# A change to a kernel

A Trainium2 kernel in raw Bass. Each change is traced through the code before it is run; then its result is given, and at the end why.

## The inputs

From the reference program:

~~~python
kernel_name = 'mk_vit_tower_cls_d4_tok_img768_r4_22caa5'
~~~

The reference program's inputs, by name, type and shape:

~~~text
x: float32 [64, 3, 84, 84]
cls_tok: float32 [1, 1, 192]
L0_tok_conv_w: float32 [192, 3, 16, 16]
L0_tok_conv_b: float32 [192]
L0_tok_pos_table: float32 [1024, 192]
L0_attn_qA: float32 [192, 48]
L0_attn_qB: float32 [48, 192]
L0_attn_kA: float32 [192, 48]
L0_attn_kB: float32 [48, 192]
L0_attn_vA: float32 [192, 48]
L0_attn_vB: float32 [48, 192]
L0_attn_o_w: float32 [192, 192]
L0_ffn_gate_w: float32 [192, 32]
L0_ffn_gate_b: float32 [32]
L0_ffn_w1: float32 [32, 192, 768]
L0_ffn_b1: float32 [32, 768]
L0_ffn_w2: float32 [32, 768, 192]
L0_ffn_b2: float32 [32, 192]
L1_attn_qkv_w: float32 [2304, 192]
L1_attn_proj_w: float32 [192, 768]
L1_attn_proj_b: float32 [192]
L1_attn_tab_kv: float32 [30, 64]
L1_attn_tab_kh: float32 [30, 64]
L1_attn_tab_vv: float32 [30, 64]
L1_attn_tab_vh: float32 [30, 64]
L1_ffn_Wg: float32 [192, 8]
L1_ffn_W1: float32 [8, 192, 768]
L1_ffn_b1: float32 [8, 768]
L1_ffn_W2: float32 [8, 768, 192]
L1_ffn_b2: float32 [8, 192]
L2_attn_qkv_w: float32 [576, 192]
L2_attn_proj_w: float32 [192, 192]
L2_attn_proj_b: float32 [192]
L2_attn_rand_matrix: float32 [12, 16, 32]
L2_ffn_ln1_g: float32 [192]
L2_ffn_ln1_b: float32 [192]
L2_ffn_in_w: float32 [576, 192]
L2_ffn_in_b: float32 [576]
L2_ffn_out_w: float32 [192, 192]
L2_ffn_out_b: float32 [192]
L2_ffn_mlp_w1: float32 [192, 768]
L2_ffn_mlp_b1: float32 [768]
L2_ffn_mlp_w2: float32 [768, 192]
L2_ffn_mlp_b2: float32 [192]
L2_ffn_ln2_g: float32 [192]
L2_ffn_ln2_b: float32 [192]
L2_ffn_gate_w: float32 [4, 192]
L2_ffn_gate_b: float32 [4]
L2_ffn_exp_w1: float32 [4, 192, 768]
L2_ffn_exp_b1: float32 [4, 768]
L2_ffn_exp_w2: float32 [4, 768, 192]
L2_ffn_exp_b2: float32 [4, 192]
L3_attn_Wq: float32 [192, 192]
L3_attn_bq: float32 [192]
L3_attn_Wk: float32 [192, 192]
L3_attn_bk: float32 [192]
L3_attn_Wv: float32 [192, 192]
L3_attn_bv: float32 [192]
L3_attn_Wo: float32 [192, 192]
L3_attn_bo: float32 [192]
L3_ffn_g1: float32 [192]
L3_ffn_b1: float32 [192]
L3_ffn_g2: float32 [192]
L3_ffn_b2: float32 [192]
L3_ffn_Wr: float32 [192]
L3_ffn_br: float32 []
L3_ffn_Wq: float32 [192, 192]
L3_ffn_bq: float32 [192]
L3_ffn_Wk: float32 [192, 192]
L3_ffn_bk: float32 [192]
L3_ffn_Wv: float32 [192, 192]
L3_ffn_bv: float32 [192]
L3_ffn_Wo: float32 [192, 192]
L3_ffn_bo: float32 [192]
L3_ffn_Wm: float32 [192, 192]
L3_ffn_bm: float32 [192]
L3_ffn_W1: float32 [192, 768]
L3_ffn_bf1: float32 [768]
L3_ffn_W2: float32 [768, 192]
L3_ffn_bf2: float32 [192]
~~~

## The kernel

This version passes the check below. Parts that the changes do not touch are left out, as marked.

~~~python
import numpy as np
import concourse.bass as bass
from concourse import mybir
from contextlib import ExitStack
F32 = mybir.dt.float32
F32R = mybir.dt.float32r
I32 = mybir.dt.int32
ALU = mybir.AluOpType
ACT = mybir.ActivationFunctionType
AX = mybir.AxisListType
D = 192
DA = 128
DB = D - DA
IMG, SLOT = 64, 26
SIDE = 5
TOK = IMG * SLOT
TILES = TOK // 128
# ... lines 18 to 28 left out
        self.sem, self.at = sem, at
class Attention:
    def __init__(self, dram, kind, H, d, G, qk, qcol, vcol, C, dve_steps, scale=1.0, bias=None, vb=None, ob=None,
                 no=2, R=96, NC=2, low_rank=False, mix=False):
        self.dram, self.kind, self.H, self.d, self.G = dram, kind, H, d, G
        self.qk, self.qcol, self.vcol, self.C, self.dve_steps = qk, qcol, vcol, C, dve_steps
        self.scale, self.bias, self.vb, self.ob, self.no = scale, bias, vb, ob, no
        self.no_q = 4 if kind == "performer" else NC
        self.R, self.NC, self.HCH, self.low_rank, self.mix = R, NC, H // NC, low_rank, mix
class Columns:
    def __init__(self, spec):
        self.at, self.n = {}, 0
# ... lines 41 to 48 left out
SHAPE_COLS = Columns([("ident", 128), ("head16", 6), ("head32", 3), ("head64", 2), ("cos", SLOT), ("sin", SLOT),
# ... lines 50 to 61 left out
def vit_tower(nc, a, out, stop=99):
# ... lines 63 to 65 left out
    def pb(name):
        return ctx.enter_context(nc.psum_tensor(name, [128, 512], F32))
    signals = {}
    def signal(name, start=START):
        signals[name] = Signal(ctx.enter_context(nc.semaphore(name)), start)
        return signals[name]
    with ctx:
        h_tok = sb("h_tok", [128, TILES, D])
        y_tok = sb("y_tok", [128, TILES, D])
        n_tok = sb("n_tok", [128, TILES, D])
# ... lines 76 to 92 left out
        AW, NARROW, MIXED_END = 5760, 2304, 3584
# ... lines 94 to 118 left out
        at = ExitStack()
        wp_hi = sb("wp_hi", [128, AW], F32R, at)
        wp_lo = sb("wp_lo", [128, AW], F32R, at)
        xs = sb("xs", [128, 3, 2, 128], F32R, at)
# ... lines 123 to 125 left out
        wp_raw = sb("wp_raw", [128, AW], scope=rw)
        low = sb("low", [48, 3 * 256 + 5 * D], scope=rw)
        rw.close()
        q_t = sb("q_t", [128, 4 * 424], scope=at)
        k_t = sb("k_t", [128, 4, 416], scope=at)
        k_x = sb("k_x", [128, 12 * 416], scope=at)
        v_x = sb("v_x", [128, 2 * 1536 + 128], scope=at)
        z_t = [sb(f"z_t{j}", [128, 12, SLOT], scope=at) for j in range(2)]
        p_t = [sb(f"p_t{j}", [128, 12, 32], scope=at) for j in range(2)]
# ... lines 135 to 140 left out
        rel_a = sb("rel_a", [128, 12, 32], scope=at)
        at.close()
        bank = [pb(f"bank{j}") for j in range(8)]
# ... lines 144 to 152 left out
        phases = []
        def base(**adds):
            b = {k: signals[k].at for k in adds}
            for k, v in adds.items():
                signals[k].at += v
            return b
# ... lines 159 to 180 left out
        def conv_phase():
            b = base(job_full=TILES, job_used=TILES)
            def tensor(pe):
                pe.wait_ge(s["conv_in"].sem, 32)
                PC = PIX // 128
                def product(t, c):
                    nc.tensor.matmul(bank[t % 8][:, 0:D], pix[:, c, 128 * t:128 * t + 128], conv_w[:, c, :],
                                     start=c == 0, stop=False)
                def bias(t):
                    nc.tensor.matmul(bank[t % 8][:, 0:D], conv_row[0:1, 128 * t:128 * t + 128],
                                     conv_row[0:1, TOK:TOK + D], start=False, stop=True)\
                        .then_inc(s["job_full"].sem, 1)
                for c in range(PC):
                    pe.wait_ge(pix_in[c], 16)
                    for t in range(8):
                        product(t, c)
                for t in range(8):
                    bias(t)
                for t in range(8, TILES):
                    pe.wait_ge(s["job_used"].sem, b["job_used"] + t - 7)
                    for c in range(PC):
                        product(t, c)
                    bias(t)
            def vector(dve):
                dve.wait_ge(s["consts_in"].sem, 16 * CONSTS)
                for t in range(TILES):
                    dve.wait_ge(s["job_full"].sem, b["job_full"] + t + 1)
                    nc.vector.tensor_tensor(h_tok[:, t, :], bank[t % 8][:, 0:D], tok0[:, t, :],
                                            ALU.add).then_inc(s["job_used"].sem, 1)
            phases.append(dict(tensor=tensor, vector=vector))
        def norm_phase(src, dst, *others):
            b = base(dve_step=2 * TILES + 2, act_step=1, scale_full=1)
            ON_DVE = 7
            def vector(dve):
                for t in range(TILES):
                    nc.vector.bn_stats(stats[:, t, :], src[:, t, :]).then_inc(s["dve_step"].sem, 1)
                for t in range(TILES):
                    dve.wait_ge(s["dve_step"].sem, b["dve_step"] + t + 1)
                    nc.vector.bn_aggr(mv[:, t, :], stats[:, t, :]).then_inc(s["dve_step"].sem, 1)
                dve.wait_ge(s["dve_step"].sem, b["dve_step"] + 2 * TILES)
                nc.vector.tensor_scalar(rstd[:, 0, :], mv[:, :, 1], LN_EPS, None,
                                        ALU.add).then_inc(s["dve_step"].sem, 1)
                dve.wait_ge(s["act_step"].sem, b["act_step"] + 1)
                nc.vector.reciprocal(rstd[:, 2, :], rstd[:, 1, :]).then_inc(s["dve_step"].sem, 1)
                dve.wait_ge(s["dve_step"].sem, b["dve_step"] + 2 * TILES + 2)
                nc.vector.scalar_tensor_tensor(rstd[:, 3, :], mv[:, :, 0], -1.0, rstd[:, 2, :], ALU.mult,
                                               ALU.mult).then_inc(s["scale_full"].sem, 1)
                for t in range(ON_DVE):
                    nc.vector.tensor_scalar(dst[:, t, :], src[:, t, :], mv[:, t, 0:1], rstd[:, 2, t:t + 1],
                                            ALU.subtract, ALU.mult)
            def scalar(act):
                preload(ACT.Sqrt)
                act.wait_ge(s["dve_step"].sem, b["dve_step"] + 2 * TILES + 1)
                nc.scalar.activation(rstd[:, 1, :], rstd[:, 0, :], ACT.Sqrt).then_inc(s["act_step"].sem, 1)
                act.wait_ge(s["scale_full"].sem, b["scale_full"] + 1)
                for t in range(ON_DVE, TILES):
                    nc.scalar.activation(dst[:, t, :], src[:, t, :], ACT.Identity, bias=rstd[:, 3, t:t + 1],
                                         scale=rstd[:, 2, t:t + 1])
            phases.append(beside(dict(vector=vector, scalar=scalar), *others))
        def transpose_b(o, x):
            ident = shp[:, SHAPE_COLS["ident"]]
# ... lines 242 to 254 stand in the diff
                    for j in range(n):
                        y = src[:, t0 + j, :]
                        nc.tensor.transpose(pa[:, 128 * j:128 * j + 128], y[:, 0:DA], ident)
                        ins = transpose_b(pbk[:, 128 * j:128 * j + 128], y)
                    ins.then_inc(s["t_full"].sem, 1)
            def scalar(act):
                def root(i):
                    t0, n = TBLK[i]
                    act.wait_ge(s["dve_step"].sem, b["dve_step"] + 2 * (t0 + n) + i + 1)
                    nc.scalar.activation(rstd[:, 1, t0:t0 + n], rstd[:, 0, t0:t0 + n], ACT.Sqrt)\
                        .then_inc(s["root"].sem, 1)
                def normalise(i):
                    t0, n = TBLK[i]
                    act.wait_ge(s["scale_full"].sem, b["scale_full"] + i + 1)
                    for t in range(t0, t0 + n):
                        ins = nc.scalar.activation(src[:, t, :], norm_of[:, t, :], ACT.Identity,
                                                   bias=rstd[:, 3, t:t + 1], scale=rstd[:, 2, t:t + 1])
                    ins.then_inc(s["normed"].sem, 1)
                def high(i):
                    t0, n = TBLK[i]
                    act.wait_ge(s["t_full"].sem, b["t_full"] + i + 1)
                    for part in range(2):
                        src_p = banks(i, n)[part]
                        c = slice(128 * t0, 128 * (t0 + n))
                        for o in ((feat[:, part, c],) if ln else ((xa_hi, xb)[part][:, c],)):
                            if ln:
                                g = DATA_COLS.lo(ln) + part
                                ins = nc.scalar.activation(o, src_p, ACT.Identity, bias=dat[:, g + 2:g + 3],
                                                           scale=dat[:, g:g + 1])
                            else:
                                ins = nc.scalar.activation(o, src_p, ACT.Identity)
                    ins.then_inc(s["hi_full"].sem, 1)
                if norm_of is not None:
                    preload(ACT.Sqrt)
                    root(0)
# ... lines 290 to 295 stand in the diff
                    normalise(2)
                    normalise(3)
                else:
                    high(0)
                for i in range(1, 4):
                    high(i)
            def vector(dve):
                def statistics(i):
                    t0, n = TBLK[i]
                    first = b["dve_step"] + 2 * t0 + i
                    for t in range(t0, t0 + n):
                        nc.vector.bn_stats(stats[:, t, :], norm_of[:, t, :]).then_inc(s["dve_step"].sem, 1)
# ... lines 308 to 331 left out
                for i, (t0, n) in enumerate(TBLK):
# ... lines 333 to 341 left out
                    nc.vector.tensor_tensor(xb[64:128, c], vb, xb[64:128, c].bitcast(F32), ALU.subtract)\
                        .then_inc(s["lo_full"].sem, 1)
# ... lines 344 to 347 left out
        def five(o, wh, wl, xh, xl, xbt, w_first, start=True, stop=True):
            parts = [(wh[0], xh), (wh[0], xl), (wl[0], xh), (wh[1], xbt), (wl[1], xbt)]
# ... lines 350 to 353 left out
        def gates(E, g_col, gb_col, kind):
# ... lines 355 to 360 left out
            def logits(pe):
                pe.wait_ge(s["dve_step"].sem, b["dve_step"] + 2)
                NJ = TOK // 4
                for j in range(4):
                    c = slice(NJ * j, NJ * (j + 1))
                    five(bank[j][0:E, 0:NJ], [gw_hi[:, 0, 0:E], gw_hi[:, 1, 0:E]],
                         [gw_lo[:, 0, 0:E], gw_lo[:, 1, 0:E]], xa_hi[:, c], xa_lo[:, c], xb[:, c], True)\
                        .then_inc(s["job_full"].sem, 1)
                pe.wait_ge(s["job_used"].sem, b["job_used"] + 4)
# ... lines 370 to 377 left out
                ins.then_inc(s["job_full"].sem, 1)
            def turn(pe):
                pe.wait_ge(s["job_full"].sem, b["job_full"] + 6)
# ... lines 381 to 386 left out
            def exponents(act):
                NJ = TOK // 4
                for j in range(4):
                    act.wait_ge(s["job_full"].sem, b["job_full"] + j + 1)
                    nc.scalar.activation(gate_t[0:E, NJ * j:NJ * (j + 1)], bank[j][0:E, 0:NJ], ACT.Identity)\
                        .then_inc(s["job_used"].sem, 1)
# ... lines 393 to 397 left out
            def keep_turned(act):
                for t in range(TILES):
                    act.wait_ge(s["t_full"].sem, b["t_full"] + t + 1)
                    nc.scalar.activation(gate_t[0:E, 128 * t:128 * t + 128], bank[1 + t % 3][0:E, 0:128],
                                         ACT.Identity).then_inc(s["t_used"].sem, 1)
            def vector(dve):
# ... lines 404 to 408 left out
                dve.wait_ge(s["job_full"].sem, b["job_full"] + 5)
# ... lines 410 to 412 left out
                def first_of(eq_src, target, dst):
                    order = shp[:, SHAPE_COLS["order8"]][:, 0:E].unsqueeze(1).to_broadcast(n3)
# ... lines 415 to 453 left out
                dve.sem_inc(s["job_full"].sem, 1)
            return dict(tensor=(logits, turn), scalar=(exponents, keep_turned), vector=vector)
        def expert_weights(E, dram, after):
            b = base(w_split=4 * E, w_in0=16 * ((E + 1) // 2), w_in1=16 * (E // 2))
            def sync(sp):
                sp.wait_ge(s[after[0]].sem, after[1])
                for e in range(min(E, 2)):
                    sp.dma_start(raw[e][:, :], dram[e]).then_inc((s["w_in0"], s["w_in1"])[e].sem, 16)
            def gpsimd(pool):
                split_weights(pool, b, 0, 0, 0)
            return dict(sync=sync), dict(gpsimd=gpsimd), b
        def split_weights(pool, b, e, j, i, before_low=None):
# ... lines 466 to 475 left out
            nc.gpsimd.tensor_tensor(w1_lo[j][:, :, :], r1, w1_hi[j][:, :, :].bitcast(F32),
                                    ALU.subtract).then_inc(s["w_split"].sem, 1)
            pool.wait_ge(s["w_split"].sem, b["w_split"] + 4 * e + 2)
            nc.gpsimd.tensor_tensor(w2[j][:, :, D:2 * D], r2, w2[j][:, :, 0:D].bitcast(F32),
                                    ALU.subtract).then_inc(s["w_split"].sem, 1)
        def experts_phase(E, dram, b1_col, b2_col, res, func, weights, gating=None):
# ... lines 482 to 495 left out
            def sync(sp):
                if E > 2:
                    with sp.Fori(0, E // 2 - 1) as i:
                        for j in range(2):
                            sp.wait_ge(s["w_split"].sem, b["w_split"] + 4 * (2 * i + j + 1))
                            sp.dma_start(raw[j][:, :], dram[bass.ds(2 * i + j + 2, 1)]
                                         .rearrange("o p n -> p (o n)")).then_inc(w_in[j].sem, 16)
            def gpsimd(pool):
                def next_weights(e, j, i):
                    pool.wait_ge(s["h_split"].sem, b["h_split"] + 24 * e + 12)
                    def before_low():
                        pool.wait_ge(s["h_split"].sem, b["h_split"] + 24 * e + 24)
                        hold(pool)
                    split_weights(pool, b, e + 1, j, i, before_low)
                if E > 1:
                    next_weights(0, 1, 0)
                    with pool.Fori(0, E // 2 - 1) as i:
                        for j in range(2):
                            next_weights(2 * i + 1 + j, j, i + 1)
# ... lines 515 to 584 left out
            def vector(dve):
# ... lines 586 to 592 left out
                def split(e, j, k):
# ... lines 594 to 599 left out
                    for m in range(HC):
# ... lines 601 to 606 left out
                        nc.vector.tensor_tensor(hid_lo[k % 2][:, m, 0:w], h,
                                                hid_hi[k % 2][:, m, 0:w].bitcast(F32),
                                                ALU.subtract).then_inc(s["h_split"].sem, 1)
# ... lines 610 to 632 left out
        def quantise_phase(x):
# ... lines 634 to 637 left out
            def tensor(pe):
                pe.wait_ge(s["dve_step"].sem, b["dve_step"] + 1)
                nc.tensor.transpose(bank[0][0:1, 0:128], top, shp[:, SHAPE_COLS["ident"]])\
                    .then_inc(s["t_full"].sem, 1)
                pe.wait_ge(s["dve_step"].sem, b["dve_step"] + 4)
                nc.tensor.matmul(bank[1][:, 0:1], row[0:1, ROW_COLS["ones"]], one[0:1, :], start=True, stop=True)\
                    .then_inc(s["job_full"].sem, 1)
            def vector(dve):
                link = chain(dve, s["dve_step"], [b["dve_step"]])
                link(nc.vector.tensor_reduce(top, v, AX.X, ALU.max, apply_absolute_value=True))
                dve.wait_ge(s["t_full"].sem, b["t_full"] + 1)
                link(nc.vector.tensor_reduce(one[0:1, :], bank[0][0:1, 0:128], AX.X, ALU.max))
                link(nc.vector.tensor_scalar(one[0:1, :], one[0:1, :], 1.0 / 127.0, None, ALU.mult))
                link(nc.vector.tensor_scalar(one[0:1, :], one[0:1, :], 1e-8, None, ALU.max))
                dve.wait_ge(s["job_full"].sem, b["job_full"] + 1)
                link(nc.vector.tensor_copy(sc, bank[1][:, 0:1]))
                link(nc.vector.reciprocal(inv, sc))
                magic = 1.5 * 2.0 ** 23
                link(nc.vector.tensor_scalar(q, v, inv, magic, ALU.mult, ALU.add))
                link(nc.vector.tensor_scalar(q, q, magic, 127.0, ALU.subtract, ALU.min))
                link(nc.vector.tensor_scalar(q, q, -128.0, sc, ALU.max, ALU.mult))
                link(nc.vector.tensor_tensor(q, q, v, ALU.subtract))
                nc.vector.tensor_tensor(v, v, q, ALU.add)
            phases.append(dict(tensor=tensor, vector=vector))
        def route_phase():
# ... lines 663 to 674 left out
            def sync(sp):
                sp.wait_ge(s["phase_done"].sem, 3 * ROUTE[0])
                sp.dma_start(k_x[0:IMG, 1800:1800 + SLOT * SLOT], a["earlier"]).then_inc(s["bridge"].sem, 16)
                sp.wait_ge(s["job_used"].sem, b["job_used"] + 4)
                sp.dma_start(turn_d[0:1, :], s_row).then_inc(s["bridge"].sem, 16)
                sp.wait_ge(s["bridge"].sem, b["bridge"] + 32)
                sp.dma_start(s26, by_image(0)).then_inc(s["bridge"].sem, 16)
                sp.wait_ge(s["dve_step"].sem, b["dve_step"] + 9)
                sp.dma_start(by_image(1), w26).then_inc(s["bridge"].sem, 16)
                sp.dma_start(by_image(2), m26).then_inc(s["bridge"].sem, 16)
                sp.wait_ge(s["bridge"].sem, b["bridge"] + 80)
                sp.dma_start(w_row, turn_d[1:2, :]).then_inc(s["bridge"].sem, 16)
                sp.dma_start(m_row, turn_d[2:3, :]).then_inc(s["bridge"].sem, 16)
            def tensor(pe):
                pe.wait_ge(s["dve_step"].sem, b["dve_step"] + 2)
                for j in range(4):
                    c = slice(NJ * j, NJ * (j + 1))
                    five(bank[j][0:2, 0:NJ], [gw_hi[:, 0, 0:2], gw_hi[:, 1, 0:2]],
                         [gw_lo[:, 0, 0:2], gw_lo[:, 1, 0:2]], xa_hi[:, c], xa_lo[:, c], xb[:, c], True)\
                        .then_inc(s["job_full"].sem, 1)
                pe.wait_ge(s["bridge"].sem, b["bridge"] + 112)
                for x in range(12):
                    r, j = BROADCAST[x]
                    pe.wait_ge(s["job_used"].sem, b["job_used"] + (4 if x < 4 else x + 1))
                    src = (w_row, s_row, m_row)[r]
                    nc.tensor.matmul(bank[4 + x % 4][:, 0:NJ], row[0:1, ROW_COLS["ones"]],
                                     src[:, NJ * j:NJ * (j + 1)], start=True, stop=True).then_inc(s["job_full"].sem, 1)
            def scalar(act):
                for j in range(4):
                    act.wait_ge(s["job_full"].sem, b["job_full"] + j + 1)
                    nc.scalar.activation(s_row[:, NJ * j:NJ * (j + 1)], bank[j][0:1, 0:NJ], ACT.Sigmoid,
                                         bias=row[0:1, ROW_COLS.lo("L3_br"):ROW_COLS.lo("L3_br") + 1])\
                        .then_inc(s["job_used"].sem, 1)
            def vector(dve):
# ... lines 709 to 731 left out
                for x in range(12):
                    r, j = BROADCAST[x]
                    dve.wait_ge(s["job_full"].sem, b["job_full"] + 4 + x + 1)
# ... lines 735 to 737 left out
                    if r == 0:
                        nc.vector.tensor_tensor(o_f[:, 0:NJ], feat[:, 0, c], p, ALU.mult)
                        link(nc.vector.tensor_tensor(o_f[:, NJ:2 * NJ], feat[:, 1, c], p, ALU.mult))
                        nc.vector.tensor_reduce(pool[:, :, mc], o_f[:, 0:2 * NJ].rearrange(
                            "p (c m t) -> p c m t", c=2, t=SLOT), AX.X, ALU.add).then_inc(s["job_used"].sem, 1)
                        dve.wait_ge(s["job_used"].sem, b["job_used"] + 4 + x + 1)
                        link(nc.vector.memset(sml[:, 140:141], 0.0))
                    elif r == 1:
# ... lines 746 to 750 left out
                        t.then_inc(s["job_used"].sem, 1)
                        dve.wait_ge(s["job_used"].sem, b["job_used"] + 4 + x + 1)
                        link(nc.vector.tensor_tensor(feat[:, :, c], feat[:, :, c], o_f[:, 0:2 * NJ].rearrange(
                            "p (c n) -> p c n", c=2), ALU.add))
                    else:
                        nc.vector.tensor_copy(mask_b[:, c], p)
                        nc.vector.tensor_copy(mask_row[:, c], p[0:1, :])
                        nc.vector.tensor_scalar(o_f[:, 0:NJ], p, -1.0, 1.0, ALU.mult, ALU.add)\
                            .then_inc(s["job_used"].sem, 1)
                        dve.wait_ge(s["job_used"].sem, b["job_used"] + 4 + x + 1)
# ... lines 761 to 764 left out
                    dve.sem_inc(s["dve_step"].sem, 1)
            BROADCAST = [(0, j) for j in range(4)] + [(r, j) for j in range(4) for r in (1, 2)]
            phases.append(dict(tensor=tensor, scalar=scalar, vector=vector, sync=sync))
        mask_b = spare_low[:, 0:TOK]
        mask_row = wp_hi[0:1, MIXED_END:MIXED_END + TOK]
        bias_hi, bias_lo = (wp_hi[0:1, MIXED_END + TOK + D * j:MIXED_END + TOK + D * j + D] for j in range(2))
        ROUTE = [0]
        def add_phase(dst, src):
            def vector(dve):
                nc.vector.tensor_tensor(dst[:, :, :], dst[:, :, :], src[:, :, :], ALU.add)
            phases.append(dict(vector=vector))
# ... lines 776 to 829 stand in the diff
            QW = n + 8
            W = H * d
            halves = 2 if W > 512 else 1
            HH, WH = H // halves, W // halves
            qk = cfg.qk
            qk_order = sorted(range(len(qk)), key=lambda y: qk[y][0][0] != "k")
            rel_kind = cfg.kind == "rel"
            kq = {"causal": [("qk", 0, 1)], "performer": [("fk", 0, 1)]}.get(cfg.kind, [("k", 0, 1), ("q", 0, 1)])
            if G == 4:
                order = [("qk", 0, 1)] if cfg.kind == "performer" else []
                order += [("exp", 2, 0), ("bd", 1, 0), ("values", 0, 0), ("v", 2, 0), ("scores", 3, 0)] + kq
                order += [("exp", 3, 0), ("bd", 2, 0), ("values", 1, 0), ("v", 3, 0)]
                order += [("fq", 0, 1)] if cfg.kind == "performer" else []
                order += [("out", 0, -1), ("scores", 0, 1), ("bd", 3, 0), ("exp", 0, 1), ("values", 2, 0), ("v", 0, 1),
                          ("back", 0, -1), ("scores", 1, 1), ("bd", 0, 1), ("exp", 1, 1), ("values", 3, 0),
                          ("v", 1, 1), ("back", 1, -1), ("scores", 2, 1)]
                dve_order = [("normalise", 1, 0), ("split", 0, -1), ("shift", 3, 0), ("normalise", 2, 0),
# ... lines 847 to 857 stand in the diff
            half = len(qk) // 2
            projected = {"qk": qk_order, "k": qk_order[:half], "q": qk_order[half:]}
            jobs = []
            for name, i, g in turns(order):
                if name in projected:
                    jobs += [("qk", i, y) for y in projected[name]]
                elif name in ("fq", "fk"):
                    jobs += [(name, i, c) for c in range(4)]
                elif name == "v":
                    jobs += [("v", G * i + g, v) for v in range(halves)]
                elif name == "scores" and rel_kind:
                    jobs.append(("rel", G * i + g, 0))
                elif name == "mass":
                    jobs.append(("mass", G * i + g, 0))
                elif name == "out":
# ... lines 873 to 880 left out
            NA, NB = len(av_banks), len(back_banks)
            C = cfg.dve_steps
# ... lines 883 to 913 left out
            def gpsimd(pool):
                nc.gpsimd.memset(n_tok[:, :, :], 0.0).then_inc(s["bd_zero"].sem, 1)
                if rel_kind:
                    nc.gpsimd.memset(rel_table, 0.0).then_inc(s["rel_table"].sem, 1)
                    pool.wait_ge(s["rel_table"].sem, b["rel_table"] + 1)
                    for k in range(4):
                        nc.gpsimd.tensor_copy(rel_table[32 * k:32 * k + 20, 64 * k:64 * k + 64],
                                              dat[32 * k:32 * k + 20, DATA_COLS["tabv"]])\
                            .then_inc(s["rel_table"].sem, 1)
                    pool.wait_ge(s["rel_table"].sem, b["rel_table"] + 5)
                def stage(t):
                    if t > 1:
                        pool.wait_ge(s["job_full"].sem, b["job_full"] + at["v", t - 2, halves - 1] + 1)
                    for p, x in enumerate((xa_hi, xa_lo, xb)):
                        o = xs[:, p, t % 2, :].rearrange("p (m s) -> p m s", s=32)[:, :, 0:SLOT]
                        nc.gpsimd.tensor_copy(o, x[:, 104 * t:104 * t + 104].rearrange("p (m s) -> p m s", s=SLOT))\
                            .then_inc(s["staged"].sem, 1)
                def blocks(t):
                    pool.wait_ge(s["staged"].sem, b["staged"] + 3 * min(t + 2, 16))
                    pool.wait_ge(s["px_full"].sem, b["px_full"] + t + 1)
                    if t > 1:
                        pool.wait_ge(s["av_full"].sem, b["av_full"] + halves * (t - 1))
                    for im in (2, 3):
                        r = slice(32 * im, 32 * im + 32)
                        nc.gpsimd.tensor_copy(p_bd[t % 2][r, :, SLOT * im:SLOT * im + SLOT],
                                              p_x[t % 2][r, 0:H, 0:SLOT]).then_inc(s["bd_low"].sem, 1)
                        pool.wait_ge(s["bd_low"].sem, b["bd_low"] + 2 * t + im - 1)
                stage(0)
                stage(1)
                pool.wait_ge(s["bd_zero"].sem, b["bd_zero"] + 1)
                for t in range(16):
                    blocks(t)
                    if t < 14:
                        stage(t + 2)
            ready = s["att_ready"].at
            def tensor(pe):
                pe.wait_ge(s["att_ready"].sem, ready)
                def job(*name):
                    pe.wait_ge(s["job_used"].sem, b["job_used"] + at[name] - 1)
                    return bank_of(at[name])
                def used(*name):
                    pe.wait_ge(s["job_used"].sem, b["job_used"] + at[name] + 1)
                def scores(i, g):
# ... lines 957 to 971 left out
                def rel_scores(i, g):
# ... lines 973 to 979 left out
                    ins.then_inc(s["job_full"].sem, 1)
                def mass(t):
# ... lines 982 to 987 left out
                    ins.then_inc(s["job_full"].sem, 1)
                def values(t, g):
# ... lines 990 to 995 left out
                    for v in range(halves):
# ... lines 997 to 1015 left out
                        ins.then_inc(s["av_full"].sem, 1)
                def projections(i, ys):
                    m = slice(n * i, n * i + n)
                    for y in ys:
                        o = job("qk", i, y)
                        c0 = cfg.qcol(y)
                        hold(pe)
                        five(o[0:R, 0:n], w_pair(wp_hi, c0, R), w_pair(wp_lo, c0, R), xa_hi[:, m], xa_lo[:, m],
                             xb[:, m], True).then_inc(s["job_full"].sem, 1)
                def features(i, f):
                    first = 0 if f == "fq" else 2
                    pe.wait_ge(s["qk_ready"].sem, b["qk_ready"] + 2 * i + (1 if f == "fk" else 2))
                    for c in range(4):
# ... lines 1029 to 1034 left out
                        nc.tensor.matmul(o, shp[0:96, h0:h0 + 96], squares[:, q0:q0 + n],
                                         start=False, stop=True).then_inc(s["job_full"].sem, 1)
                def value_projection(t):
                    pe.wait_ge(s["staged"].sem, b["staged"] + 3 * (t + 1))
                    for v in range(halves):
                        o = job("v", t, v)[:, 0:WH]
                        c0 = cfg.vcol + WH * v
                        five(o, w_pair(wp_hi, c0, WH), w_pair(wp_lo, c0, WH), xs[:, 0, t % 2, :], xs[:, 1, t % 2, :],
                             xs[:, 2, t % 2, :], False).then_inc(s["job_full"].sem, 1)
                def project_out(i):
                    pe.wait_ge(s["o_split"].sem, b["o_split"] + i + 1)
                    for k in range(2):
                        o = job("out", i, k)[:, 0:n]
                        c0 = 64 * k
# ... lines 1049 to 1064 left out
                        ins.then_inc(s["job_full"].sem, 1)
# ... lines 1066 to 1093 left out
            def scalar(act):
                act.wait_ge(s["att_ready"].sem, ready)
                act.wait_ge(s["bd_zero"].sem, b["bd_zero"] + 1)
                def job(*name):
                    act.wait_ge(s["job_full"].sem, b["job_full"] + at[name] + 1)
                    return bank_of(at[name])
                def projections(i, ys):
                    if cfg.kind != "performer":
                        act.wait_ge(s["k_done"].sem, b["k_done"] + i)
                    for y in ys:
# ... lines 1104 to 1108 left out
                            ins.then_inc(s["job_used"].sem, 1)
                            continue
                        dst = {"q": q_t[0:R, qcols(c)], "k": k_chunk(c), "qr": q_turned[:, n * (c % 2):n * (c % 2) + n],
# ... lines 1112 to 1117 left out
                        ins.then_inc(s["job_used"].sem, 1)
                    if cfg.kind == "performer":
                        act.wait_ge(s["job_used"].sem, b["job_used"] + at["qk", i, qk_order[-1]] + 1)
# ... lines 1121 to 1124 left out
                def features(i, f):
                    if f == "fk":
                        act.wait_ge(s["k_done"].sem, b["k_done"] + i)
                    for c in range(4):
                        dst = q_t[0:96, qcols(c)] if f == "fq" else k_chunk(c)
                        nc.scalar.activation(dst, job(f, i, c)[0:96, 0:n], ACT.Exp)\
                            .then_inc(s["job_used"].sem, 1)
# ... lines 1132 to 1136 left out
                            act.wait_ge(s["av_full"].sem, b["av_full"] + halves * (t - 1))
# ... lines 1138 to 1148 left out
                        ins.then_inc(s["job_used"].sem, 1)
# ... lines 1150 to 1152 left out
                        act.wait_ge(s["av_full"].sem, b["av_full"] + halves * (t - 1))
# ... lines 1154 to 1158 left out
                def mass(t, g):
                    nc.scalar.activation(rel_mass[g], job("mass", t, 0)[:, 0:384], ACT.Identity)\
                        .then_inc(s["job_used"].sem, 1)
# ... lines 1162 to 1164 left out
                        .then_inc(s["job_used"].sem, 1)
# ... lines 1166 to 1170 left out
                def values(i, g):
# ... lines 1172 to 1176 left out
                    for v in range(halves):
                        act.wait_ge(s["av_full"].sem, b["av_full"] + halves * t + v + 1)
                        src = bank[av_banks[(halves * t + v) % NA]][:, 0:104 * m].rearrange("p (c n) -> p c n", c=m)
                        dst = o4[:, v * m:v * m + m, g, :]
# ... lines 1181 to 1188 left out
                def project_out(i):
                    for k in range(2):
                        o = job("out", i, k)[:, 0:n]
                        dst = feat[:, k, n * i:n * i + n]
# ... lines 1193 to 1197 left out
                        ins.then_inc(s["job_used"].sem, 1)
# ... lines 1199 to 1218 left out
            def vector(dve):
                dve.wait_ge(s["att_ready"].sem, ready)
# ... lines 1221 to 1227 left out
                def spread(i):
                    if cfg.kind == "causal":
                        dve.wait_ge(s["job_used"].sem, b["job_used"] + at["qk", i, qk_order[-1]] + 1)
# ... lines 1231 to 1239 left out
                    for c in range(NC):
                        last = ("fk", i, c) if cfg.kind == "performer" else ("qk", i, qk.index(("k", c)))
                        dve.wait_ge(s["job_used"].sem, b["job_used"] + at[last] + 1)
# ... lines 1243 to 1252 left out
                def shift(t, g):
# ... lines 1254 to 1263 left out
                    if cfg.kind == "log2":
                        link(nc.vector.tensor_reduce(mx, sc, AX.X, ALU.max))
                        link(nc.vector.tensor_scalar(mx, mx, LOG2E, None, ALU.mult))
                        nc.vector.scalar_tensor_tensor(z, sc, LOG2E, bc(mx.unsqueeze(2), n3), ALU.mult,
                                                       ALU.subtract).then_inc(s["s_used"].sem, 1)
# ... lines 1269 to 1284 left out
                    src = sc
                    if cfg.kind == "causal":
# ... lines 1287 to 1289 left out
                        src = z
                    if cfg.kind == "rel":
                        dve.wait_ge(s["job_used"].sem, b["job_used"] + at["rel", t, 0] + 1)
# ... lines 1293 to 1318 left out
                        src = z
# ... lines 1320 to 1322 left out
                def normalise(t, g):
# ... lines 1324 to 1335 left out
                    if cfg.kind == "rel":
                        if t:
                            dve.wait_ge(s["job_full"].sem, b["job_full"] + at["mass", t - 1, 0] + 1)
# ... lines 1339 to 1360 left out
                def split_result(i):
                    o_f = result(i)
                    if i:
                        dve.wait_ge(s["job_used"].sem, b["job_used"] + at["out", i - 1, 1] + 1)
# ... lines 1365 to 1399 left out
                assert done[0] == b["it_dve"] + C * NI, (cfg.dram, (done[0] - b["it_dve"]) / NI)
            for name, uses in (("s_used", cfg.kind != "softmax"), ("z_full", cfg.kind in ("softmax", "rel", "causal")),
                               ("p_full", cfg.kind != "performer"),
                               ("qk_ready", cfg.kind == "performer")):
                if not uses:
                    signals[name].at = b[name]
            phases.append(beside(dict(tensor=tensor, scalar=scalar, vector=vector, gpsimd=gpsimd), *others))
        qk4 = [("q", 0), ("q", 1), ("k", 0), ("k", 1)]
        std = dict(H=12, d=16, G=4, qk=qk4, qcol=lambda x: 96 * x, vcol=2 * D, C=3 * D)
        l0 = Attention("L0_att", "causal", 6, 32, 4, [(k, c) for k in ("q", "qr", "k", "kr") for c in range(2)],
                    lambda x: 96 * x, 4 * D, 5 * D, 25, scale=32 ** -0.5, low_rank=True)
        l1 = Attention("L1_att", "rel", 12, 64, 2, [(k, c) for k in ("q", "k") for c in range(6)],
                    lambda x: 128 * x, 12 * 128, 18 * 128, 65, scale=0.125, ob="L1_ob", no=6, R=128, NC=6)
        l2a = Attention("L2_att", "performer", dve_steps=17, ob="L2a_ob", NC=4, **std)
        l2f = Attention("L2_fat", "softmax", dve_steps=17, scale=0.25, bias="L2f", vb="L2f_vb", ob="L2f_ob", **std)
        l3a = Attention("L3_att", "log2", dve_steps=41, bias="L3a", vb="L3a_vb", ob="L3a_ob", **std)
        l3f = Attention("L3_fat", "softmax", dve_steps=19, scale=0.25, bias="L3f", vb="L3f_vb", ob="L3f_ob", mix=True,
                     **std)
# ... lines 1418 to 1438 stand in the diff
        features_phase(y_tok, split)
        experts_phase(1, a["L2_mlp"], "L2m_b1", "L2m_b2", y_tok, ACT.Gelu, w)
        load, split, w = expert_weights(4, a["L2_exp"], ("phase_done", 3 * len(phases)))
        features_phase(n_tok, load, split, ln="ln_L2f2", norm_of=y_tok)
# ... lines 1443 to 1449 stand in the diff
        norm_phase(h_tok, y_tok)
# ... lines 1451 to 1457 stand in the diff
        experts_phase(1, a["L3_mlp"], "L3_b1", "L3_b2", y_tok, ACT.Gelu, w)
        add_phase(h_tok, y_tok)
        block = ctx.enter_context(nc.Block())
        loads = [(shp[:, :], a["shape_pack"]), (dat[:, :], a["data_pack"]), (row[:, :], a["row_pack"]),
                 (tok0[:, :, :], a["tok0"])]
        CONSTS = len(loads)
        started = [n for n in names if signals[n] and n not in
                   ("consts_in", "conv_in", "w_in0", "w_in1", "att_in", "out_done", "bridge", "phase_done", "holds")]
        def run(eng, kind):
            for n, ph in enumerate(phases):
                if kind in ph:
                    ph[kind](eng)
                if kind != "gpsimd":
                    eng.drain().then_inc(s["phase_done"].sem, 1)
                eng.wait_ge(s["phase_done"].sem, 3 * (n + 1))
        @block.sync
        def _(sp):
            for dst, src in ((conv_w[:, :, :], a["conv_w"]), (conv_row[:, :], a["conv_row"])):
                sp.dma_start(dst, src).then_inc(s["conv_in"].sem, 16)
            for c in range(PIX // 128):
                sp.dma_start(pix[:, c, :], a["pixels"][:, c, :]).then_inc(pix_in[c], 16)
            for dst, src in loads:
                sp.dma_start(dst, src).then_inc(s["consts_in"].sem, 16)
# ... lines 1481 to 1483 left out
            sp.wait_ge(s["phase_done"].sem, 3 * len(phases))
            sp.dma_start(out, h_tok[:, :, :]).then_inc(s["out_done"].sem, 16)
            sp.wait_ge(s["out_done"].sem, 16)
        @block.gpsimd
        def _(pool):
            for n in started:
                pool.sem_inc(signals[n].sem, START)
# ... lines 1491 to 1534 left out
def expert_pack(w1, w2):
    E = w1.shape[0]
# ... lines 1537 to 1658 left out
~~~

## The check

Each version is built for the chip and then run in the instruction-level simulator with its race detector on. The run must end, and the outputs must be finite and agree with the reference within bounds. A version can fail by a data race, a semaphore race, a deadlock, NaN or inf, wrong values, a read of memory that it has not written, or a refusal by the build. The simulator fills memory that was never written with NaN and refuses most reads of bytes that still belong to an earlier tile.

## Change 1, to the kernel above

~~~diff
--- before.py
+++ after.py
@@ -242,13 +242,17 @@
             nc.tensor.transpose(o, x[:, DB:D], ident)
             return nc.tensor.transpose(o[0:DB, :], x[:, DA:D], ident)
         TBLK = [(0, 2), (2, 4), (6, 4), (10, 3)]
-        def features_phase(src, *others, ln=None, norm_of=None):
+        def features_phase(src, *others, ln=None, norm_of=None, products=None):
             b = base(t_full=4, t_used=4, dve_step=2 * TILES + 4, root=4, normed=4, hi_full=4, scale_full=4, lo_full=4, hi_step=8 if ln else 0)
             ident = shp[:, SHAPE_COLS["ident"]]
             def banks(i, n):
                 return bank[2 * i][:, 0:128 * n], bank[2 * i + 1][:, 0:128 * n]
             def tensor(pe):
+                if products:
+                    products["tensor"](pe)
                 for i, (t0, n) in enumerate(TBLK):
+                    if products and i in (1, 2):
+                        products["kept"](pe, 1 if i == 1 else 5)
                     if norm_of is not None:
                         pe.wait_ge(s["normed"].sem, b["normed"] + i + 1)
                     pa, pbk = banks(i, n)
@@ -290,6 +294,8 @@
                     root(1)
                     normalise(0)
                     root(2)
+                    if products:
+                        products["scalar"](act)
                     normalise(1)
                     root(3)
                     high(0)
@@ -776,54 +782,74 @@
         def attention_weights(cfg, after):
             cols = 2 * cfg.C + (cfg.no + (2 if cfg.mix else 0)) * D
             low_rank = cfg.low_rank
-            b = base(att_in=32 if low_rank else 16, att_hi=1, att_ready=1, pool_step=1, lo_full=0, job_full=10 if low_rank else 0,
-                     job_used=10 if low_rank else 0)
+            ON_POOL, ON_ACT = (cols, cols) if cols <= NARROW else (cols // 3, cols * 2 // 3)
+            shared = ON_POOL < cols
+            b = base(att_in=32 if low_rank or shared else 16, att_hi=2 * shared, att_ready=1 + shared,
+                     pool_step=2, job_full=5 * low_rank, job_used=5 * low_rank)
             n, QW = 4 * cfg.G * SLOT, 4 * cfg.G * SLOT + 8
-            pads = [xs[:, p, :, :].rearrange("p j (m s) -> p (j m) s", s=32)[:, :, SLOT:32] for p in range(3)] + [p[:, :, SLOT:32] for p in p_t] + [v_x[:, :]]
-            pads += [q_t[:, 0:cfg.no_q * QW].rearrange("p (c n) -> p c n", n=QW)[:, :, n:QW], rel_a[:, :, 20:32]]
+            pads = [xs[:, p, :, :].rearrange("p j (m s) -> p (j m) s", s=32)[:, :, SLOT:32] for p in range(3)]
+            pads += [p[:, :, SLOT:32] for p in p_t] + [v_x[:, :], rel_a[:, :, 20:32]]
+            q_pads = q_t[:, 0:cfg.no_q * QW].rearrange("p (c n) -> p c n", n=QW)[:, :, n:QW]
+            def high(c0, c1):
+                return wp_hi[:, c0:c1], wp_raw[:, c0:c1]
+            def low_part(c0, c1):
+                return wp_lo[:, c0:c1], wp_raw[:, c0:c1], wp_hi[:, c0:c1].bitcast(F32), ALU.subtract
             def sync(sp):
-                sp.wait_ge(s["phase_done"].sem, 3 * after)
+                if after:
+                    sp.wait_ge(s["phase_done"].sem, 3 * after)
                 if low_rank:
                     sp.dma_start(low[:, :], a[cfg.dram + "_low"]).then_inc(s["att_in"].sem, 16)
                     sp.dma_start(wp_raw[:, 2 * cfg.C:cols], a[cfg.dram]).then_inc(s["att_in"].sem, 16)
+                elif shared:
+                    sp.dma_start(wp_raw[:, 0:ON_POOL], a[cfg.dram][:, 0:ON_POOL]).then_inc(s["att_in"].sem, 16)
+                    sp.wait_ge(s["att_in"].sem, b["att_in"] + 16)
+                    sp.dma_start(wp_raw[:, ON_POOL:cols], a[cfg.dram][:, ON_POOL:cols])\
+                        .then_inc(s["att_in"].sem, 16)
                 else:
                     sp.dma_start(wp_raw[:, 0:cols], a[cfg.dram]).then_inc(s["att_in"].sem, 16)
-            def tensor(pe):
-                if not low_rank:
-                    return
+            def products(pe):
                 pe.wait_ge(s["att_in"].sem, b["att_in"] + 32)
-                pe.wait_ge(s["lo_full"].sem, b["lo_full"] + 4)
                 for m in range(5):
                     f = (0, 0, 1, 1, 2)[m]
                     for k in range(2):
-                        n = 2 * m + k
-                        if n >= 4:
-                            pe.wait_ge(s["job_used"].sem, b["job_used"] + n - 3)
-                        nc.tensor.matmul(bank[n % 4][:, 0:D], low[:, 256 * f + 128 * k:256 * f + 128 * k + 128],
-                                         low[:, 768 + D * m:768 + D * m + D], start=True, stop=True)\
-                            .then_inc(s["job_full"].sem, 1)
+                        ins = nc.tensor.matmul(bank[3 + m][:, D * k:D * k + D],
+                                               low[:, 256 * f + 128 * k:256 * f + 128 * k + 128],
+                                               low[:, 768 + D * m:768 + D * m + D], start=True, stop=True)
+                    ins.then_inc(s["job_full"].sem, 1)
+            def products_kept(pe, m):
+                pe.wait_ge(s["job_used"].sem, b["job_used"] + m)
+            def keep_products(act):
+                for m in range(5):
+                    act.wait_ge(s["job_full"].sem, b["job_full"] + m + 1)
+                    dst = wp_raw[:, 0:2 * cfg.C].rearrange("p (k c) -> p k c", k=2)[:, :, D * m:D * m + D]
+                    nc.scalar.activation(dst, bank[3 + m][:, 0:2 * D].rearrange("p (k c) -> p k c", k=2),
+                                         ACT.Identity).then_inc(s["job_used"].sem, 1)
             def scalar(act):
-                for m in range(5 if low_rank else 0):
-                    for k in range(2):
-                        n = 2 * m + k
-                        act.wait_ge(s["job_full"].sem, b["job_full"] + n + 1)
-                        c = k * cfg.C + D * m
-                        nc.scalar.activation(wp_raw[:, c:c + D], bank[n % 4][:, 0:D], ACT.Identity)\
-                            .then_inc(s["job_used"].sem, 1)
-                act.wait_ge(s["att_in"].sem, b["att_in"] + (32 if low_rank else 16))
+                act.wait_ge(s["att_in"].sem, b["att_in"] + 32)
+                for c0, c1 in ((ON_ACT, cols), (ON_POOL, ON_ACT)):
+                    nc.scalar.activation(*high(c0, c1), ACT.Identity).then_inc(s["att_hi"].sem, 1)
+            def vector(dve):
+                dve.wait_ge(s["att_hi"].sem, b["att_hi"] + 1)
+                nc.vector.tensor_tensor(*low_part(ON_ACT, cols)).then_inc(s["att_ready"].sem, 1)
+            def gpsimd(pool):
+                for m in pads:
+                    nc.gpsimd.memset(m.bitcast(F32) if m.dtype == F32R else m, 0.0)
+                pool.wait_ge(s["att_in"].sem, b["att_in"] + (32 if low_rank else 16))
                 if low_rank:
-                    act.wait_ge(s["job_used"].sem, b["job_used"] + 10)
-                nc.scalar.activation(wp_hi[:, 0:cols], wp_raw[:, 0:cols], ACT.Identity)\
-                    .then_inc(s["att_hi"].sem, 1)
-            def gpsimd(pool):
-                for m in pads[:-2] + pads[-1:]:
-                    nc.gpsimd.memset(m.bitcast(F32) if m.dtype == F32R else m, 0.0)
-                pool.wait_ge(s["att_hi"].sem, b["att_hi"] + 1)
-                nc.gpsimd.tensor_tensor(wp_lo[:, 0:cols], wp_raw[:, 0:cols], wp_hi[:, 0:cols].bitcast(F32),
-                                        ALU.subtract).then_inc(s["pool_step"].sem, 1)
+                    pool.wait_ge(s["job_used"].sem, b["job_used"] + 5)
+                nc.gpsimd.tensor_copy(*high(0, ON_POOL)).then_inc(s["pool_step"].sem, 1)
                 pool.wait_ge(s["pool_step"].sem, b["pool_step"] + 1)
-                nc.gpsimd.memset(pads[-2], 0.0).then_inc(s["att_ready"].sem, 1)
-            return dict(sync=sync, tensor=tensor, scalar=scalar, gpsimd=gpsimd)
+                ins = nc.gpsimd.tensor_tensor(*low_part(0, ON_POOL))
+                if shared:
+                    pool.wait_ge(s["att_hi"].sem, b["att_hi"] + 2)
+                    ins = nc.gpsimd.tensor_tensor(*low_part(ON_POOL, ON_ACT))
+                ins.then_inc(s["pool_step"].sem, 1)
+                pool.wait_ge(s["pool_step"].sem, b["pool_step"] + 2)
+                nc.gpsimd.memset(q_pads, 0.0).then_inc(s["att_ready"].sem, 1)
+            parts = dict(sync=sync, gpsimd=gpsimd)
+            if shared:
+                parts.update(scalar=scalar, vector=vector)
+            return parts, dict(tensor=products, scalar=keep_products, kept=products_kept)
         def attention(cfg, res, *others):
             G, R, NC, HCH, H, d, no = cfg.G, cfg.R, cfg.NC, cfg.HCH, cfg.H, cfg.d, cfg.no
             NI, n = IMG // (4 * G), 4 * G * SLOT
@@ -847,11 +873,11 @@
                              ("spread", 0, 1), ("normalise", 3, 0), ("shift", 0, 1), ("normalise", 0, 1),
                              ("back", 0, -1), ("shift", 1, 1), ("back", 1, -1), ("shift", 2, 1)]
             else:
-                order = [("k", 0, 1), ("bd", 0, 0), ("mass", 0, 0), ("q", 0, 1), ("scores", 0, 1), ("values", 0, 0),
-                         ("v", 0, 1), ("out", 0, -1), ("bd", 1, 0), ("mass", 1, 0), ("exp", 0, 1), ("scores", 1, 1),
-                         ("values", 1, 0), ("v", 1, 1), ("back", 0, -1), ("exp", 1, 1)]
-                dve_order = [("normalise", 0, 0), ("split", 0, -1), ("spread", 0, 1), ("normalise", 1, 0),
-                             ("shift", 0, 1), ("shift", 1, 1), ("back", 0, -1)]
+                order = [("values", 0, 0), ("k", 0, 1), ("bd", 1, 0), ("q", 0, 1), ("v", 0, 1), ("mass", 1, 0),
+                         ("scores", 0, 1), ("values", 1, 0), ("exp", 0, 1), ("v", 1, 1), ("out", 0, -1), ("bd", 0, 1),
+                         ("mass", 0, 1), ("scores", 1, 1), ("exp", 1, 1), ("back", 0, -1)]
+                dve_order = [("normalise", 1, 0), ("split", 0, -1), ("spread", 0, 1), ("shift", 0, 1),
+                             ("normalise", 0, 1), ("back", 0, -1), ("shift", 1, 1)]
             def turns(steps):
                 return [(name, i + ahead, g) for i in range(-1, NI + 1) for name, g, ahead in steps
                         if 0 <= i + ahead < NI]
@@ -1418,21 +1444,22 @@
         def scores_done():
             return "s_full", signals["s_full"].at + 16
         conv_phase()
-        features_phase(n_tok, attention_weights(l0, 1), norm_of=h_tok)
+        weights, products = attention_weights(l0, 0)
+        features_phase(n_tok, weights, norm_of=h_tok, products=products)
         load, split, w = expert_weights(32, a["L0_exp"], scores_done())
         attention(l0, h_tok, load)
         features_phase(n_tok, split, norm_of=h_tok)
         g = gates(32, "L0_g", "L0_gb", "softmax")
         experts_phase(32, a["L0_exp"], "L0_b1", "L0_b2", h_tok, ACT.Gelu, w, g)
-        features_phase(n_tok, attention_weights(l1, len(phases)), norm_of=h_tok)
+        features_phase(n_tok, attention_weights(l1, len(phases))[0], norm_of=h_tok)
         load, split, w = expert_weights(8, a["L1_exp"], ("av_full", signals["av_full"].at + 2 * 14))
         attention(l1, h_tok, load)
         features_phase(n_tok, split, norm_of=h_tok)
         g = gates(8, "L1_g", None, "top1")
         experts_phase(8, a["L1_exp"], "L1_b1", "L1_b2", h_tok, ACT.Silu, w, g)
-        features_phase(n_tok, attention_weights(l2a, len(phases)), norm_of=h_tok)
+        features_phase(n_tok, attention_weights(l2a, len(phases))[0], norm_of=h_tok)
         attention(l2a, h_tok)
-        norm_phase(h_tok, y_tok, attention_weights(l2f, len(phases)))
+        norm_phase(h_tok, y_tok, attention_weights(l2f, len(phases))[0])
         features_phase(n_tok, ln="ln_L2f1", norm_of=y_tok)
         load, split, w = expert_weights(1, a["L2_mlp"], scores_done())
         attention(l2f, y_tok, load)
@@ -1443,7 +1470,7 @@
         g = gates(4, "L2_g", "L2_gb", "top2")
         experts_phase(4, a["L2_exp"], "L2e_b1", "L2e_b2", y_tok, ACT.Gelu, w, g)
         add_phase(h_tok, y_tok)
-        norm_phase(h_tok, n_tok, attention_weights(l3a, len(phases)))
+        norm_phase(h_tok, n_tok, attention_weights(l3a, len(phases))[0])
         quantise_phase(n_tok)
         features_phase(n_tok)
         attention(l3a, h_tok)
@@ -1451,7 +1478,7 @@
         features_phase(n_tok, ln="ln_L3f1", norm_of=y_tok)
         ROUTE[0] = len(phases)
         route_phase()
-        phases.append(attention_weights(l3f, len(phases)))
+        phases.append(attention_weights(l3f, len(phases))[0])
         load, split, w = expert_weights(1, a["L3_mlp"], scores_done())
         attention(l3f, y_tok, load)
         features_phase(n_tok, split, ln="ln_L3f2", norm_of=y_tok)
~~~

### Trace

1. Hunks in order.
 - `features_phase` gains `products`: PE runs product matmuls first, with `kept` waits before blocks 1 and 2. ACT runs `keep_products` between `root(2)` and `normalise(1)`.
 - `attention_weights` is rewritten: splits `ON_POOL`/`ON_ACT`, semaphores `att_in`, `att_hi`, `att_ready`, `pool_step`, `job_full`, `job_used`; buffers `wp_raw`, `low`, `wp_hi`, `wp_lo`, `q_t` pads; banks 3 to 7; `lo_full` wait dropped; SP may start with no phase wait.
 - The `else` branch of `order`/`dve_order` (G=2, the "rel" layer l1) is reordered.
 - Call sites take `[0]`; l0 uses `after=0`.

2. Product banks. `bank[3 + m]`, m=0..4, is banks 3..7. `banks(i, n)` gives 0,1 / 2,3 / 4,5 / 6,7. Block 0 touches none of the product banks. Before block 1 `kept(pe, 1)` waits for bank 3 to be evacuated; before block 2 `kept(pe, 5)` waits for all five. Two `start=True` matmuls share a bank at columns 0:192 and 192:384. The Trainium skill's PSUM page says a first matmul clears the bits over the bank, not the data; neither half accumulates afterwards, so both survive. ACT waits `job_full` m+1, raised by the second matmul, and PE matmuls complete in order. Sound.

3. Does ACT stall against PE? PE products need only `att_in` 32, which SP supplies. Normalise(0) precedes `keep_products`, so block 0 is not held up. No cycle.

4. Counts for l0. cols = 2*960+2*192 = 2304, equal to `NARROW`, so `shared` is False. `att_in` 32 from two DMAs, `job_full` 5, `job_used` 5, `att_ready` 1, `att_hi` 0, `pool_step` 2: all match the increments. Destination `wp_raw` viewed (k c) with k=2, slice 192m, shape [128,2,192], matches 384 bank columns.

5. Counts for l1. cols = 4608+1152 = 5760, `ON_POOL`=1920, `ON_ACT`=3840. SP waits for the first 16 before issuing the second DMA, so Pool's 16 can only mean the first. ACT raises `att_hi` for (3840,5760) and then (1920,3840). DVE takes 1, Pool takes 2. `att_ready` is 1 from DVE plus 1 from Pool, and `ready` is the sum. The other layers have cols 1536 or 1920 and are not shared.

6. Is `q_pads` zeroed while `wp_raw` is still read? `q_t` takes the place of `wp_raw` after `rw.close()`. For l1 the pads lie below 6*216 = 1296, inside the Pool range 0:1920. The first Pool subtract has no increment, but each Q7 core takes its instructions in turn and the second subtract's semaphore needs all eight cores. DVE and ACT read from 1920 upwards. `v_x` starts 33408 bytes past that base, after `wp_raw` plus `low` at 29952. Closed.

7. `after=0`: SP may now write `low` and `wp_raw` during `conv_phase`. Whether `pix`, `conv_w` or `tok0` share those bytes is decided in lines 94 to 125, left out. This stays open and nothing is rested on it.

8. l1 reorder: liveness. NI=8, t=2i+g. Turn -1 on PE/ACT: k(0), q(0), v(0), scores(0), exp(0), v(1), bd(0), mass(0), scores(1), exp(1). DVE: spread(0), shift(0), normalise(0), shift(1). Turn 3: values(6), k(4), bd(7), q(4), v(8), mass(7), scores(8), values(7), exp(8), v(9), out(2), bd(8), mass(8), scores(9), exp(9), back(2). DVE starts with normalise(7), whose exp(7) ended turn 2, then split(2), spread(4), shift(8), normalise(8), which waits `mass` 7, already ahead on PE. Pool's blocks(8) follows stage(9), needing v(7) of turn 2. No cycle shows. Turn 8 has only out(7), back(7), split(7). The multiset of steps is unchanged.

9. Does anything outside depend on the old order? An unchanged line beside the reorder does: `expert_weights(8, a["L1_exp"], ("av_full", signals["av_full"].at + 2 * 14))`. H*d = 768 so `halves` is 2, and 28 counts mean values(0) to values(13) are done. SP then runs `sp.dma_start(raw[e][:, :], dram[e])`.

10. Old PE order in turn 6: k(7), bd(12), mass(12), q(7), scores(14), values(12), v(14), out(5), bd(13), mass(13), exp(14), scores(15), values(13). The last scores stood before values(13), so 28 covered all sixteen scores and their `rel` matmuls.

11. New PE order in turn 6: values(12), k(7), bd(13), q(7), v(14), mass(13), scores(14), values(13), exp(14), v(15), out(5), bd(14), mass(14), scores(15). The count 28 now arrives with scores(15) still ahead. That step waits on DVE's shift and normalise work, so the DMA has ample time to land first. On this semaphore, covering scores(15) now takes a count from values(14), such as 30.

12. Does `raw` share bytes with what scores read? Its allocation is in left-out lines. Printed evidence: every other load issued during attention uses `scores_done()`, that is `s_full` + 16, so `raw` is free only once all scores are finished. This fits operands such as `q_t` and `k_x`. In l1 a `rel` job follows each scores step, which would explain a trigger past `s_full`. The gate on values(13) served that purpose only through queue order, and that order is gone. Nothing else orders SP's write with PE's scores(15) or `rel`(15) reads.

13. Remaining places. The `[0]` call sites match the tuple return. Pool `tensor_copy` to F32R in SBUF involves no PSUM. `lo_full` can go because the products now stand ahead of the blocks' transposes in PE's queue; step 2's `kept` waits guard the banks in that new order.

14. Ranking. The weights rewrite holds on its printed lines. The chief fault is the stale `2 * 14` trigger: the expert DMA into `raw` is no longer ordered after the last l1 scores. The open `after=0` overlay would fail the same way. Forecast: a data race between the expert-weight DMA and scores reads, with doubt left by the unseen allocation.

Verdict before the run: it fails with a data race (chance of passing: 27 in 100).

### Result

The version read memory that it had not written, or went out of bounds.

~~~text
RuntimeError: Attempt to read data for sbuf tensor q_t (id: 54) accessed memory that's potentially conflicting with
  - raw0 (line 65, 
~~~

## Trying a fix

Steps 9 to 12 found it: the cut message has a read of `q_t` meeting `raw0`, likely `scores(15)` after the `2 * 14` load. The reordered `order` set it off. The trigger can count `values(14)`, for which 30 serves; the `scores_done()` loads, for G=4 layers, keep their order.

~~~diff
--- before.py
+++ after.py
@@ -1453,5 +1453,5 @@
         experts_phase(32, a["L0_exp"], "L0_b1", "L0_b2", h_tok, ACT.Gelu, w, g)
         features_phase(n_tok, attention_weights(l1, len(phases))[0], norm_of=h_tok)
-        load, split, w = expert_weights(8, a["L1_exp"], ("av_full", signals["av_full"].at + 2 * 14))
+        load, split, w = expert_weights(8, a["L1_exp"], ("av_full", signals["av_full"].at + 2 * 15))
         attention(l1, h_tok, load)
         features_phase(n_tok, split, norm_of=h_tok)
~~~

The TensorE queue now holds all sixteen scores and their `rel` matmuls before `values(14)`, so count 30 covers every read of `q_t` there. What remains after it, `mass(15)`, `values(15)` and the last `out` and `back` steps, also followed the old trigger, so `raw` should be free of it. The total of 32 is still above 30, so no wait is left open. The main risk is a second fault in the unseen `after=0` overlay or in left-out waits of the reordered layer. Chance of passing: 85 in 100.

The patched version passed the check.

The run confirms that count 30 removes the conflict with the rest of the change in place; the patched version was not run on a chip. It is a cure: the load now starts after `values(14)`, which the TensorE queue holds behind `scores(15)`. It gives up the load's overlap with `values(14)`. That 30 covers "every read of `q_t`" leans on left-out lines, and the `after=0` overlay was not tested alone.

## Why change 1 failed

The deciding rule comes from the code: a load into shared bytes must follow their last reader. Matmuls complete in program order (the Trainium skill, TensorE page), so a count on a later `values` step can stand for earlier scores. Before the change that queue order protected the line.

A chip could be harmed too (not run): no semaphore in the printed lines separates the DMA from the read, so query data could be replaced by expert weights.

The trace in hindsight. Steps 9 to 12 reach the true cause, and step 11 gives a count that serves, 30. The false step is 14: "Forecast: a data race between the expert-weight DMA and scores reads". It classed the fault without asking what the check reports first. Step 11 had already said that "the DMA has ample time to land first". Once that DMA has written, a later read meets bytes that belong to another tensor. The check as printed says that the simulator "refuses most reads of bytes that still belong to an earlier tile", and a refusal of this kind is what was reported.

The turn lists of steps 10 and 11 hold. Step 11's "waits on DVE's shift and normalise work" rests on lines left out, but the order of the list already releases SP early.

The open question of step 7, the `after=0` load, stands unchanged in the patched version. That version passed the check, so the check found no conflict from that load; it was not run on a chip.

To carry over. When a step list is reordered, recompute every count elsewhere that stands for "the last reader is done" through queue order. If the early write lands over an overlapping tensor before the late read, this simulator may refuse the read instead of reporting a race, as it did here.
